# A change to a kernel

A Trainium2 kernel in raw Bass. Each change is traced through the code before it is run; then its result is given, and at the end why.

## The inputs

From the reference program:

~~~python
kernel_name = 'mk_xattn_ffn_d1_seqx_r8_b68cb5'
~~~

The reference program's inputs, by name, type and shape:

~~~text
x: float32 [8, 256, 128]
ctx_1024: float32 [8, 256, 128]
L0_xattn_W_Q: float32 [128, 128]
L0_xattn_W_K: float32 [128, 128]
L0_xattn_W_V: float32 [128, 128]
L0_xattn_W_O: float32 [128, 128]
L0_ffn_Wr: float32 [128, 8]
L0_ffn_br: float32 [8]
L0_ffn_W1: float32 [8, 128, 256]
L0_ffn_b1: float32 [8, 256]
L0_ffn_W2: float32 [8, 256, 128]
L0_ffn_b2: float32 [8, 128]
~~~

## The kernel

This version passes the check below. Parts that the changes do not touch are left out, as marked.

~~~python
from contextlib import ExitStack
import concourse.bass as bass
from concourse import mybir
F32 = mybir.dt.float32
F32R = mybir.dt.float32r
BF16 = mybir.dt.bfloat16
U32 = mybir.dt.uint32
I32 = mybir.dt.int32
ALU = mybir.AluOpType
ACT = mybir.ActivationFunctionType
AX = mybir.AxisListType
# ... lines 12 to 20 stand in the diff
    H, DH = 8, D // 8
    E = br.shape[0]
    HID = 2 * D
    TT = S // P
    NT = B * TT
    HC = HID // P
    PAIRS = H // 2
    UNITS = TT * TT
    HQ = H * P
    BANK = 512
# ... lines 31 to 35 left out
    group_of = {b: g for g, members in enumerate(GROUPS) for b in members}
    region = [len(members) * S for members in GROUPS]
    tiles = [2 * len(members) * TT + E - 1 for members in GROUPS]
    first_tile = [sum(tiles[:g]) for g in range(len(GROUPS))]
    MAXT = -(-max(tiles) // 4) * 4
    BUFS, Y_BUFS, H_BUFS = 6, 6, 3
    with ExitStack() as stack:
        def sb(name, shape, dt=F32):
            return stack.enter_context(nc.sbuf_tensor(name, shape, dt))
        def ps(name, shape, dt=F32):
            return stack.enter_context(nc.psum_tensor(name, shape, dt))
        def sem(name):
            return stack.enter_context(nc.semaphore(name))
        ident = sb("ident", [P, P])
        neg_ident = sb("neg_ident", [P, P], F32R)
# ... lines 51 to 56 stand in the diff
        e_row = [sb(f"e_row{g}", [P, E]) for g in range(len(GROUPS))]
        neg_half = sb("neg_half", [P, 2 * B])
        fill = sb("fill", [P, ROW])
        w_qkvo = sb("w_qkvo", [P, 4, D])
# ... lines 61 to 68 left out
        ln1_neg = sb("ln1_neg", [P, NT])
        ln1_off = sb("ln1_off", [P, NT])
        minus_one = sb("minus_one", [P, NT])
        xn = sb("xn", [P, 3, TT, D])
        xnT = sb("xnT", [P, S])
        q_parts = sb("q_parts", [P, 2, S], F32R)
# ... lines 75 to 81 stand in the diff
        e_sb = sb("e_sb", [P, UNITS, HQ])
        half_sum = sb("half_sum", [P, HQ // 2])
# ... lines 84 to 87 left out
        attn = sb("attn", [P, 2, TT, H, S])
        headsT = sb("headsT", [P, S])
        x1 = sb("x1", [P, NT, D])
        ln2_stats = sb("ln2_stats", [P, TT, 6])
        ln2_mv = sb("ln2_mv", [P, TT, 2])
        ln2_var = sb("ln2_var", [P, TT])
# ... lines 94 to 107 stand in the diff
        pos_f = sb("pos_f", [P, 2, TT])
        pos = sb("pos", [P, 2, NT], U32)
        xg = [nc.dram_tensor(f"xg{g}", (E * region[g], ROW), F32, kind="Internal").ap() for g in range(len(GROUPS))]
        ytok = nc.dram_tensor("ytok", (2 * B * S, D), F32, kind="Internal").ap()
# ... lines 112 to 146 left out
        post_ps = ps("post_ps", [P, BANK])
# ... lines 148 to 160 left out
        k_done, k_hi_made, k_lo_made = sem("k_done"), sem("k_hi_made"), sem("k_lo_made")
        q_spilled, k_spilled, k_spilled2 = sem("q_spilled"), sem("k_spilled"), sem("k_spilled2")
        k_stack_in, q_stack_in = [sem("k_stack_in0"), sem("k_stack_in1")], [sem("q_stack_in0"), sem("q_stack_in1")]
        v_done, v_taken = sem("v_done"), sem("v_taken")
        scores_done, max_made, shifted, exp_made = (
            sem("scores_done"), sem("max_made"), sem("shifted"), sem("exp_made"))
        sum_step = sem("sum_step")
        sum_made = [sem(f"sum_made{u}") for u in range(UNITS)]
# ... lines 169 to 174 stand in the diff
            sem("ln1_off_step"), sem("ln1_off_made"), sem("ln2_off_made"))
        k_low_done, q_low_done = sem("k_low_done"), sem("q_low_done")
        x1T_done, x1T_taken, logits_done, logits_made = (
            sem("x1T_done"), sem("x1T_taken"), sem("logits_done"), sem("logits_made"))
        router_step, chosen_made, rank_done, slot_made, slot_step, pos_made = (
            sem("router_step"), sem("chosen_made"), sem("rank_done"), sem("slot_made"), sem("slot_step"), sem("pos_made"))
        gap_made, count_made, table_step, where_done, where_made = (
            sem("gap_made"), sem("count_made"), sem("table_step"), sem("where_done"), sem("where_made"))
        table_made, dup_step, skip_made = sem("table_made"), sem("dup_step"), sem("skip_made")
        filled = [sem(f"filled{g}") for g in range(len(GROUPS))]
# ... lines 185 to 187 left out
        xg_done, xgT_taken, h_done, relu_made, y_done, ids_made, y_made = (
# ... lines 189 to 193 left out
        def wait(eng, semaphore, n):
            if n > 0:
                eng.wait_ge(semaphore, n)
        def group_end(b):
            return b == GROUPS[group_of[b]][-1]
# ... lines 199 to 201 left out
        def last_of_group(n):
            g, at = group_at(n)
            return first_tile[g] + tiles[g] - 1
        def steps_before(i):
            return sum(FFN_STEPS.get(j, 0) for j in range(i))
# ... lines 207 to 223 stand in the diff
            return h_ps[:, 0:P] if b < EARLY else e_rcp[:, u, :]
        def hidden(n):
            if roomy(n) and n % 2:
# ... lines 227 to 232 left out
        def y_ps(n):
            if roomy(n) and n % 2:
                return score_ps[:, 0, BANK:BANK + P]
            return xy_ps[:, 0:P]
        SLOTS = UNITS * B
        PERIODS = B + 2
        def pool_sums(n):
# ... lines 240 to 246 stand in the diff
        def _(sp):
            def spill_k(b):
                sp.wait_ge(k_hi_made, b + 1)
                sp.wait_ge(k_lo_made, b + 1)
                for part, spilled in enumerate((k_spilled, k_spilled2)):
                    src = k_parts[:, part, :].bitcast(F32).unsqueeze(1).to_broadcast([P, 2, S])
# ... lines 253 to 311 left out
            def copy_rows(b):
                sp.wait_ge(x1n_made, b + 1)
# ... lines 314 to 320 stand in the diff
                        spill_k(b + 2)
                    if u == 2:
                        load_k_stack(b + 2)
# ... lines 324 to 330 stand in the diff
                for m in range(loads_before(n), loads_before(n + 1)):
                    load_tile(m)
# ... lines 333 to 348 left out
            spill_q(1)
            load_k_stack(1)
# ... lines 351 to 357 stand in the diff
            for b in GROUPS[0]:
                load_y(b)
            for n in range(tiles[0] + 8, sum(tiles)):
                load_tile(n)
            for b in GROUPS[0]:
# ... lines 363 to 370 left out
        def _(pe):
# ... lines 372 to 387 left out
            def transpose_xn(b):
# ... lines 389 to 391 left out
                for t in range(TT):
                    mm = nc.tensor.transpose(kv_ps[:, t * P:(t + 1) * P], xn[:, b % 3, t, :], ident[:])
# ... lines 394 to 397 left out
            def project_v(b):
                pe.wait_ge(q_hi_made, max(b + 1, 2))
                pe.wait_ge(q_lo_made, max(b + 1, 2))
                wait(pe, v_taken, b)
                for t in range(TT):
                    mm = nc.tensor.matmul(kv_ps[:, t * P:(t + 1) * P], ctxT[:, b, t * P:(t + 1) * P],
                                          w_qkvo[:, 2, :], start=True, stop=True)
                mm.then_inc(v_done, 1)
            def scores(b, u):
                n, kt, qt = UNITS * b + u, u // TT, u % TT
# ... lines 408 to 411 left out
                for j in range(PAIRS):
                    mm = nc.tensor.matmul(
# ... lines 414 to 417 left out
            def subtract_max(b, u):
                pe.wait_ge(max_made, UNITS * b + u + 1)
                m4 = shift_m[:, u % 2, :].unsqueeze(1).to_broadcast([P, BANK // P, P])
                for half in range(2):
                    mm = nc.tensor.matmul(score_ps[:, u % 2, half * BANK:(half + 1) * BANK], neg_ident[:], m4,
                                          start=False, stop=True, skip_group_check=True)
                mm.then_inc(shifted, 1)
            def head_sum(b, u):
                if not 0 <= b < B or sum_by(b, u) != "pe":
# ... lines 427 to 432 stand in the diff
                mm.then_inc(sum_made[u], 1)
            def attend_values(b):
                pe.wait_ge(attn_made, UNITS * (b + 1))
                pe.wait_ge(v_taken, b + 1)
                wait(pe, slot_made, b)
                if b and group_end(b - 1):
                    pe.wait_ge(count_made, group_of[b - 1] + 1)
                for odd in range(2):
# ... lines 441 to 447 stand in the diff
            def project_out(b):
                pe.wait_ge(heads_taken, b + 1)
                for t in range(TT):
                    mm = nc.tensor.matmul(post_ps[:, t * P:(t + 1) * P], headsT[:, t * P:(t + 1) * P],
                                          w_qkvo[:, 3, :], start=True, stop=True)
                mm.then_inc(wo_done, 1)
            def transpose_x1(b):
                pe.wait_ge(x1_made, b + 1)
                pe.wait_ge(x1n_made, b + 1)
                for t in range(TT):
                    mm = nc.tensor.transpose(post_ps[:, t * P:(t + 1) * P], xrow[:, TT * b + t, 0, 0:D], ident[:])
                mm.then_inc(x1T_done, 1)
            def route(b):
                if b == 0:
                    pe.wait_ge(small_in, 32)
                pe.wait_ge(x1T_taken, b + 1)
                for t in range(TT):
                    mm = nc.tensor.matmul(post_ps[:, t * E:(t + 1) * E], x1T[:, t * P:(t + 1) * P], wr_sb[:],
                                          start=True, stop=True)
                mm.then_inc(logits_done, 1)
            def rank(b):
                g = group_of[b]
                if b == 0:
                    pe.wait_ge(pool_made, 1)
                pe.wait_ge(chosen_made, b + 1)
                at, head = TT * b, TT * GROUPS[g][0]
                nc.tensor.matmul(post_ps[:, 32:32 + TT * E], before[:], chosen[:, at:at + TT, :].rearrange("p t e -> p (t e)"),
                                 start=True, stop=False, skip_group_check=True)
                for t in range(head, at):
                    nc.tensor.matmul(post_ps[:, 32:32 + TT * E], ones[:], chosen[:, t:t + 1, :].to_broadcast([P, TT, E]),
                                     start=False, stop=False, skip_group_check=True)
                nc.tensor.matmul(post_ps[:, 32 + E:32 + 2 * E], ones[:], chosen[:, at, :], start=False, stop=True,
                                 skip_group_check=True).then_inc(rank_done, 1)
                if group_end(b):
                    pe.wait_ge(slot_made, b + 1)
                    for t in range(head, at + TT):
                        mm = nc.tensor.matmul(post_ps[:, 64:64 + E], ones[:], chosen[:, t, :], start=(t == head),
                                              stop=(t == at + TT - 1), skip_group_check=True)
                    mm.then_inc(rank_done, 1)
# ... lines 487 to 509 left out
            def expert_up(n):
                pe.wait_ge(wb_in[n % BUFS], 16 * (n // BUFS + 1))
                pe.wait_ge(xgT_taken, n + 1)
                pe.wait_ge(attn_made, UNITS * EARLY)
                wait(pe, relu_made, n - 1 if roomy(n) and roomy(n - 1) else n)
                for c in range(HC):
                    mm = nc.tensor.matmul(hidden(n)[:, c * P:(c + 1) * P], wb[:, n % BUFS, c * P:(c + 1) * P],
                                          xgT[:, n % 3, :], start=True, stop=True)
                mm.then_inc(h_done, 1)
# ... lines 519 to 525 stand in the diff
                mm.then_inc(y_done, 1)
            def place_table(g):
# ... lines 528 to 530 left out
                for c in range(3):
                    mm = nc.tensor.matmul(table_ps(g)[:, c * MAXT:(c + 1) * MAXT], where_f[:, c:c + 1].to_broadcast([P, P]),
                                          ident[:, 0:MAXT], start=True, stop=True)
                mm.then_inc(where_done, 1)
            def step(k):
                if tile_at(k, 0) is not None:
                    find_experts(tile_at(k, 0))
                    transpose_tile(tile_at(k, 0))
                if tile_at(k, 1) is not None:
                    expert_up(tile_at(k, 1))
                if tile_at(k, 2) is not None:
                    expert_down(tile_at(k, 2))
            def turn(n):
                b, u = divmod(n, UNITS)
                old, done, coming = b - 2, b - 1, b + 2
                if n == TABLE_TURNS[0]:
                    place_table(0)
                elif n == TABLE_TURNS[1]:
                    place_table(1)
                if u == 1:
                    if coming < B:
# ... lines 552 to 566 stand in the diff
                    if coming < B:
                        transpose_xn(coming)
# ... lines 569 to 590 stand in the diff
            project_k(0)
            transpose_xn(0)
# ... lines 593 to 596 left out
            scores(0, 0)
            scores(0, 1)
# ... lines 599 to 605 stand in the diff
        @block.scalar
        def _(act):
            def take(dst, src, done, b, made):
                act.wait_ge(done, b + 1)
                nc.scalar.activation(dst, src, ACT.Copy).then_inc(made, 1)
            def normalise(dst, src, off, rstd, t):
                return nc.scalar.activation(dst, src, ACT.Identity, bias=off[:, t:t + 1], scale=rstd[:, t:t + 1])
            def make_xn(b):
                act.wait_ge(ln1_off_made, 1 if b == 2 else 2)
                wait(act, xnT_done, b - 2)
                for t in range(TT * b, TT * b + TT):
# ... lines 617 to 622 stand in the diff
                op.then_inc(x1n_made, 1)
            def take_k_lo(b):
                act.wait_ge(k_low_done, b - 1)
                nc.scalar.activation(k_parts[:, 1, :], kv_ps[:, 0:S], ACT.Copy).then_inc(k_lo_made, 1)
            def take_q_lo(b):
                act.wait_ge(q_low_done, b - 1)
                nc.scalar.activation(q_parts[:, 1, :], kv_ps[:, 0:S], ACT.Copy).then_inc(q_lo_made, 1)
            def take_k_hi(b):
                wait(act, k_spilled, 16 * b)
                wait(act, k_spilled2, 16 * b)
                take(k_parts[:, 0, :], kv_ps[:, 0:S], k_done, b, k_hi_made)
            def take_xnT(b):
                wait(act, q_done, b)
                take(xnT[:], kv_ps[:, 0:S], xnT_done, b, xnT_taken)
            def take_q_hi(b):
# ... lines 638 to 647 stand in the diff
                act.wait_ge(shifted, n + 1)
                wait(act, attn_made, n - 3)
                nc.scalar.activation(e_sb[:, u, :], score_ps[:, u % 2, :], ACT.Exp, scale=SCALE).then_inc(exp_made, 1)
            def invert_sum(b, u):
# ... lines 652 to 654 left out
                nc.scalar.activation(log_sum[:, u, :], src, ACT.Ln).then_inc(log_made, 1)
# ... lines 656 to 658 left out
            def take_heads(b):
                wait(act, wo_done, b)
                take(headsT[:], post_ps[:, 0:S], av_done, b, heads_taken)
            def take_x1T(b):
                wait(act, logits_done, b)
                take(x1T[:], post_ps[:, 0:S], x1T_done, b, x1T_taken)
# ... lines 665 to 667 left out
            def relu(n):
                act.wait_ge(h_done, n + 1)
                wait(act, y_done, n - H_BUFS + 1)
# ... lines 671 to 674 left out
            def step(k):
                if tile_at(k, 0) is not None:
                    take_xgT(tile_at(k, 0))
# ... lines 678 to 684 stand in the diff
                b, u = divmod(n, UNITS)
# ... lines 686 to 714 stand in the diff
                    if coming < B:
                        take_q_hi(coming)
# ... lines 717 to 723 stand in the diff
            x_rows = x.rearrange("b (t p) d -> p (b t) d", p=P)
            act.dma_start(x_all[:, TT:2 * TT, :], x_rows[:, TT:2 * TT, :]).then_inc(x1_in, 16)
            act.dma_start(ctxT[:, 1, :], ctx_t[1]).then_inc(ctx_in[1], 16)
            act.dma_start(ctxT[:, 2, :], ctx_t[2]).then_inc(ctx_in[2], 16)
            act.dma_start(x_all[:, 2 * TT:NT, :], x_rows[:, 2 * TT:NT, :]).then_inc(x_in, 16)
            act.dma_start(wr_sb[:], wr).then_inc(small_in, 16)
            act.dma_start(br_sb[:], br.unsqueeze(0).to_broadcast([P, E])).then_inc(small_in, 16)
# ... lines 731 to 734 left out
            take_xnT(1)
            take_q_hi(1)
# ... lines 737 to 743 stand in the diff
            for k in range(tiles[0] + 2, sum(tiles) + 4):
                step(k)
        @block.vector
        def _(dve):
# ... lines 748 to 763 left out
            def add_residual(b):
                dve.wait_ge(wo_done, b + 1)
                nc.vector.tensor_tensor(x1[:, TT * b:TT * b + TT, :].rearrange("p t d -> p (t d)"), post_ps[:, 0:S],
                                        x_all[:, TT * b:TT * b + TT, :].rearrange("p t d -> p (t d)"),
                                        ALU.add).then_inc(x1_made, 1)
            def ln2(b):
                dve.wait_ge(x1_made, b + 1)
                for t in range(TT):
                    op = nc.vector.bn_stats(ln2_stats[:, t, :], x1[:, TT * b + t, :])
                op.then_inc(ln2_step, 1)
                dve.wait_ge(ln2_step, 2 * b + 1)
                for t in range(TT):
# ... lines 776 to 782 stand in the diff
                dve.wait_ge(q_hi_made, b + 1)
                nc.vector.tensor_tensor(q_parts[:, 1, :], kv_ps[:, 0:S], q_parts[:, 0, :].bitcast(F32),
                                        ALU.subtract).then_inc(q_lo_made, 1)
            def k_lo(b):
                wait(dve, k_spilled2, 16 * b)
                dve.wait_ge(k_hi_made, b + 1)
                nc.vector.tensor_tensor(k_parts[:, 1, :], kv_ps[:, 0:S], k_parts[:, 0, :].bitcast(F32),
                                        ALU.subtract).then_inc(k_lo_made, 1)
# ... lines 791 to 794 left out
            def head_sum(b, u):
                if sum_by(b, u) != "dve":
                    return
                dve.wait_ge(exp_made, UNITS * b + u + 1)
                nc.vector.tensor_reduce(e_sum[:, u, :], e_sb[:, u, :].rearrange("p (h q) -> p q h", h=H),
                                        AX.X, ALU.add).then_inc(sum_made[u], 1)
            def normalize(b, u):
                kt, qt = u // TT, u % TT
                dve.wait_ge(rcp_made, UNITS * b + u + 1)
                if u == 0:
                    wait(dve, av_done, b - 1)
                nc.vector.tensor_tensor(attn[:, b % 2, kt, :, qt * P:(qt + 1) * P],
                                        e_sb[:, u, :].rearrange("p (h q) -> p h q", h=H),
# ... lines 808 to 840 stand in the diff
                nc.vector.tensor_tensor(slot[:], post_ps[:, 32:32 + TT * E].rearrange("p (t e) -> p t e", e=E),
# ... lines 842 to 852 stand in the diff
                nc.vector.tensor_copy(count[:], post_ps[:, 64:64 + E]).then_inc(count_made, 1)
            def make_table(g):
                steps = iter(range(TABLE_STEPS * g + 1, TABLE_STEPS * (g + 1) + 1))
                def made(op):
                    op.then_inc(table_step, 1)
                    dve.wait_ge(table_step, next(steps))
# ... lines 859 to 889 left out
            def take_table(g):
                dve.wait_ge(where_done, g + 1)
                nc.vector.tensor_copy(where[g][:], table_ps(g)[:, 0:2 * MAXT].rearrange("p (c n) -> p c n", c=2)).then_inc(where_made, 1)
                nc.vector.tensor_scalar(is_dup[:], table_ps(g)[:, 2 * MAXT:3 * MAXT], row_no[:, 0:1], 0.0, ALU.add,
                                        ALU.is_lt).then_inc(dup_step, 1)
                dve.wait_ge(dup_step, g + 1)
                nc.vector.tensor_scalar(skip[g][:], is_dup[:], float(NOWHERE), None, ALU.mult).then_inc(skip_made, 1)
            def give_y(n):
# ... lines 898 to 900 left out
                wait(dve, y_sent[n % Y_BUFS], 16 * (n // Y_BUFS))
                dve.wait_ge(xt_in[n % BUFS], 16 * (n // BUFS + 1))
                nc.vector.tensor_tensor(ids[:, n % Y_BUFS:n % Y_BUFS + 1], xt[:, n % BUFS, D:D + 1].bitcast(U32), skip[g][:, at:at + 1],
                                        ALU.max).then_inc(ids_made, 1)
                dve.wait_ge(y_done, n + 1)
                nc.vector.tensor_tensor(y[:, n % Y_BUFS, :], y_ps(n), wb[:, n % BUFS, B2_AT:B2_AT + D], ALU.add).then_inc(y_made, 1)
# ... lines 907 to 912 stand in the diff
                nc.vector.tensor_scalar(gap_exp1[:, at], gap_exp[:, at], 1.0, None, ALU.add).then_inc(gate_step, 1)
                dve.wait_ge(gate_step, 2 * g + 1)
                nc.vector.reciprocal(gate1[:, at], gap_exp1[:, at]).then_inc(gate_step, 1)
                dve.wait_ge(gate_step, 2 * g + 2)
                nc.vector.tensor_tensor(gate2[:, at], gate1[:, at], gap_exp[:, at], ALU.mult).then_inc(gates_made, 1)
            def combine(b):
                g = group_of[b]
# ... lines 920 to 935 left out
            def turn(n):
                b, u = divmod(n, UNITS)
                old, done = b - 2, b - 1
                if 0 < n < SLOTS:
# ... lines 940 to 971 stand in the diff
            ln1(0, TT, 0)
# ... lines 973 to 976 left out
            nc.vector.tensor_scalar(neg_ident[:], ident[:], -1.0, None, ALU.mult).then_inc(neg_ident_made, 1)
# ... lines 978 to 981 left out
            nc.vector.memset(v_pad[:], 0.0).then_inc(v_zeroed, 1)
            q_lo(1)
# ... lines 984 to 990 stand in the diff
            make_gates(0)
            make_gates(1)
            for k, n in enumerate(range(tiles[0] + 8, sum(tiles))):
                if k % 2 == 0 and k // 2 < len(GROUPS[0]):
                    combine(GROUPS[0][k // 2])
# ... lines 996 to 999 left out
        def _(pool):
# ... lines 1001 to 1012 left out
            def head_sum(b, u):
                if sum_by(b, u) != "pool":
                    return
                at = 2 * pool_sums(UNITS * b + u)
                pool.wait_ge(exp_made, UNITS * b + u + 1)
                e = e_sb[:, u, :]
                nc.gpsimd.tensor_tensor(half_sum[:], e[:, 0:HQ // 2], e[:, HQ // 2:HQ], ALU.add).then_inc(sum_step, 1)
                pool.wait_ge(sum_step, at + 1)
                nc.gpsimd.tensor_tensor(quarter_sum[:], half_sum[:, 0:HQ // 4], half_sum[:, HQ // 4:HQ // 2],
                                        ALU.add).then_inc(sum_step, 1)
                pool.wait_ge(sum_step, at + 2)
                nc.gpsimd.tensor_tensor(e_sum[:, u, :], quarter_sum[:, 0:P], quarter_sum[:, P:2 * P],
                                        ALU.add).then_inc(sum_made[u], 1)
            def ln2_end(b):
                pool.wait_ge(ln2_var_made, b + 1)
                wait(pool, x1n_made, b)
                nc.gpsimd.tensor_tensor(ln2_rstd[:], ln2_var[:], neg_half[:, 0:TT], ALU.pow).then_inc(ln2_rstd_made, 1)
# ... lines 1030 to 1045 stand in the diff
            def send_y(n):
                pool.wait_ge(ids_made, n + 1)
                pool.wait_ge(y_made, n + 1)
                nc.gpsimd.indirect_dma_start(
                    ytok, bass.IndirectOffsetOnAxis(ap=ids[:, n % Y_BUFS:n % Y_BUFS + 1], axis=0), y[:, n % Y_BUFS, :], None,
                    bounds_check=2 * B * S - 1, oob_is_err=False).then_inc(y_sent[n % Y_BUFS], 16)
            def send_step(k):
                if tile_at(k, 2) is not None:
# ... lines 1054 to 1070 stand in the diff
            nc.gpsimd.memset(ident[:], 0.0).then_inc(ident_zeroed, 1)
            pool.wait_ge(ident_zeroed, 1)
            nc.gpsimd.affine_select(out=ident[:], in_=ident[:], compare_op=ALU.not_equal, fill=1.0, base=0,
                                    pattern=[[-1, P]], channel_multiplier=1).then_inc(ident_made, 1)
# ... lines 1075 to 1082 left out
            nc.gpsimd.affine_select(out=before[:], in_=ones[:], compare_op=ALU.is_gt, fill=0.0, base=0,
                                    pattern=[[1, P]], channel_multiplier=-1).then_inc(const_step, 1)
            nc.gpsimd.affine_select(out=tri[:], in_=tri[:], compare_op=ALU.is_ge, fill=0.0, base=0,
                                    pattern=[[1, E], [-1, E]], channel_multiplier=0).then_inc(const_step, 1)
            nc.gpsimd.iota(fill[:, D:D + 1].bitcast(I32), pattern=[[0, 1]], base=NOWHERE,
                           channel_multiplier=1).then_inc(const_step, 1)
            ln1_rest(2 * TT, 3 * TT, 2)
            ln1_rest(3 * TT, NT, 3)
            for n in range(2 * B):
                c, b = n // B, n % B
                op = nc.gpsimd.iota(xrow[:, TT * b:TT * b + TT, c, D].bitcast(I32), pattern=[[P, TT]],
                                    base=c * B * S + b * S, channel_multiplier=1)
# ... lines 1095 to 1100 stand in the diff
                nc.gpsimd.iota(e_row[g][:], pattern=[[region[g], E]], base=0, channel_multiplier=0,
                               allow_small_or_imprecise_dtypes=True)
# ... lines 1103 to 1109 stand in the diff
def kernel(x, ctx_1024, L0_xattn_W_Q, L0_xattn_W_K, L0_xattn_W_V, L0_xattn_W_O, L0_ffn_Wr, L0_ffn_br,
           L0_ffn_W1, L0_ffn_b1, L0_ffn_W2, L0_ffn_b2):
# ... lines 1112 to 1114 left out
    E, HID = L0_ffn_b1.shape
# ... lines 1116 to 1141 left out
~~~

## The check

Each version is built for the chip and then run in the instruction-level simulator with its race detector on. The run must end, and the outputs must be finite and agree with the reference within bounds. A version can fail by a data race, a semaphore race, a deadlock, NaN or inf, wrong values, a read of memory that it has not written, or a refusal by the build. The simulator fills memory that was never written with NaN and refuses most reads of bytes that still belong to an earlier tile. The race detector takes semaphore waits and drains, with what follows from them, as order. Queue order serves between TensorE's matmuls and transposes, except in the row-tile case below; on another engine it does not order a compute instruction's write after an earlier compute instruction's read, whatever the distance. It also counts as data races, when nothing orders them, two engines on one PSUM bank and 32-partition quadrant, reads included; two matmuls from different row tiles of one tiling mode into one bank and quadrant; and two Pool instructions in which different Q7 cores both read or both write the same 16 partitions, the cores being counted from each operand's start partition. A wait on an engine's compute instruction covers its earlier compute instructions. Most reads of SBUF or PSUM bytes last written under another tensor's name are refused, padding included.

## Change 1, to the kernel above

~~~diff
--- before.py
+++ after.py
@@ -12,9 +12,10 @@
 P = 128
 EPS = 1e-5
 GROUPS = ((0, 1, 2, 3), (4, 5, 6, 7))
-FFN_STEPS = {26: 2, 27: 2, 28: 2, 29: 2, 30: 2, 31: 2, 32: 2, 33: 2, 34: 1, 35: 1, 36: 2, 37: 2, 38: 2, 39: 1}
+FFN_STEPS = {27: 2, 29: 2, 31: 3, 32: 1, 33: 2, 34: 2, 35: 2, 36: 1, 37: 1, 38: 2, 39: 1, 40: 6}
 EARLY = 6
-HEAD_SUMS = (("pe", "pool", "pe", "pool"),) * EARLY + (("pool", "dve", "pool", "dve"),) * 2
+HEAD_SUMS = (("pool", "pe", "pool", "pe"),) * 8
+LATE_NORM = 5
 NOWHERE = 1 << 16
 def build(nc, x, ctx_t, w_attn, wr, br, w_experts, w2_experts, out):
     B, S, D = x.shape
@@ -51,6 +52,7 @@
         before = sb("before", [P, P], BF16)
         ones = sb("ones", [P, P], BF16)
         iota8 = sb("iota8", [P, E])
+        iota8_u = sb("iota8_u", [P, E], U32)
         row_no = sb("row_no", [P, 1])
         tri = sb("tri", [P, E, E])
         at_k = sb("at_k", [P, E])
@@ -75,7 +77,7 @@
         k_parts = sb("k_parts", [P, 2, S], F32R)
         k_stack = sb("k_stack", [P, 2, PAIRS, S], F32R)
         q_stack = sb("q_stack", [P, 2, PAIRS, 2, S], F32R)
-        v_pad = sb("v_pad", [P, 3, TT, H, 32])
+        v_pad = sb("v_pad", [P, 4, TT, H, 32])
         q_scratch = nc.dram_tensor("q_scratch", (2, P, 2, S), F32, kind="Internal").ap()
         k_scratch = nc.dram_tensor("k_scratch", (2, 2, P, 2, S), F32, kind="Internal").ap()
         shift_m = sb("shift_m", [P, 2, P], F32R)
@@ -94,14 +96,14 @@
         ln2_rstd = sb("ln2_rstd", [P, TT])
         ln2_neg = sb("ln2_neg", [P, TT])
         ln2_off = sb("ln2_off", [P, TT])
+        ln2_log = sb("ln2_log", [P, TT])
         xrow = sb("xrow", [P, NT, 2, ROW])
         x1T = sb("x1T", [P, S])
         logits = sb("logits", [P, TT, E])
-        top8 = sb("top8", [P, TT, 8])
+        top8 = sb("top8", [P, NT, 8])
         top8_at = sb("top8_at", [P, TT, 8], U32)
-        top2_at = sb("top2_at", [P, 2, TT])
         gap = sb("gap", [P, NT])
-        onehot = sb("onehot", [P, 2, TT, E])
+        onehot = sb("onehot", [P, 2, TT, E], BF16)
         chosen = sb("chosen", [P, NT, E], BF16)
         slot = sb("slot", [P, TT, E])
         slot_of = sb("slot_of", [P, 2, TT, E])
@@ -169,6 +171,7 @@
         log_made, rcp_made, attn_made = sem("log_made"), sem("rcp_made"), sem("attn_made")
         av_done, heads_taken, wo_done, x1_made = (
             sem("av_done"), sem("heads_taken"), sem("wo_done"), sem("x1_made"))
+        ln2_log_made = sem("ln2_log_made")
         ln2_step, ln2_var_made, ln2_neg_made, ln2_rstd_made, x1n_made, xrow_made = (
             sem("ln2_step"), sem("ln2_var_made"), sem("ln2_neg_made"), sem("ln2_rstd_made"), sem("x1n_made"), sem("xrow_made"))
         ln1_off_step, ln1_off_made, ln2_off_made = (
@@ -207,17 +210,19 @@
         def steps_in(i):
             return range(steps_before(i), steps_before(i + 1))
         FREE = tiles[0]
-        assert steps_before(UNITS * (B + 2)) == tiles[0] + 2
+        assert sum(FFN_STEPS.values()) == tiles[0] + 2
         def tile_at(step, lag):
             g = 0 if step < tiles[0] + 2 else 1
             at = step - lag - (tiles[0] + 2) * g
             return first_tile[g] + at if 0 <= at < tiles[g] else None
         def roomy(n):
             return n >= FREE
-        def mid_step(i):
-            return steps_in(i)[0:1]
-        def late_steps(i):
-            return steps_in(i)[1:]
+        def slot_of_step(k):
+            return next(i for i in sorted(FFN_STEPS) if k in steps_in(i))
+        def downs_before(i):
+            return max(0, min(tiles[0], steps_before(i) - 2))
+        def last_pe_sum(i):
+            return max(m for m in range(min(i, SLOTS)) if sum_by(m // UNITS, m % UNITS) == "pe")
         def sum_by(b, u):
             return HEAD_SUMS[b][u]
         def rcp_at(b, u):
@@ -240,7 +245,8 @@
             return sum(1 for k in range(n) if sum_by(k // UNITS, k % UNITS) == "pool")
         def table_ps(g):
             return kv_ps if g == 0 else post_ps
-        TABLE_TURNS = (UNITS * (GROUPS[0][-1] + 3), UNITS * (GROUPS[1][-1] + 2) + 3)
+        TURNS = UNITS * PERIODS + 2
+        TABLE_TURNS = (UNITS * (GROUPS[0][-1] + 3) + 2, UNITS * (GROUPS[1][-1] + 3))
         FIRST_LOADS = min(FFN_STEPS) - 1
         block = stack.enter_context(nc.Block())
         @block.sync
@@ -314,7 +320,7 @@
                 sp.dma_start(xrow[:, TT * b:TT * b + TT, 1, 0:D], xrow[:, TT * b:TT * b + TT, 0, 0:D]).then_inc(xrow_made, 16)
             def turn(n):
                 b, u = divmod(n, UNITS)
-                if u == 1 and 0 <= b - 2 < B:
+                if u == 2 and 0 <= b - 2 < B:
                     copy_rows(b - 2)
                 if b + 2 < B:
                     if u == 1:
@@ -324,7 +330,7 @@
                     if u == 3:
                         spill_q(b + 2)
                         load_q_stack(b + 2)
-                if n == UNITS:
+                if n == 2 * UNITS:
                     load_weights()
                 elif n == 3 * UNITS:
                     prefill(1)
@@ -351,7 +357,7 @@
             load_q_stack(1)
             sp.dma_start(ctxT[:, 3:B, :], ctx_t[3:B].rearrange("b d s -> d b s")).then_inc(ctx_rest_in, 16)
             prefill(0)
-            for n in range(UNITS * PERIODS + 1):
+            for n in range(TURNS):
                 turn(n)
             for n in range(tiles[0], tiles[0] + 8):
                 load_tile(n)
@@ -427,6 +433,7 @@
                     return
                 pe.wait_ge(exp_made, UNITS * b + u + 1)
                 wait(pe, log_made, UNITS * b + u - 1)
+                wait(pe, y_made, downs_before(UNITS * b + u + 1))
                 for h in range(H):
                     mm = nc.tensor.matmul(xy_ps[:, 0:P], ident[:], e_sb[:, u, h * P:(h + 1) * P],
                                           start=(h == 0), stop=(h == H - 1))
@@ -441,7 +448,7 @@
                     for kt in range(TT):
                         for g in range(PAIRS):
                             h = 2 * g + odd
-                            mm = nc.tensor.matmul(post_ps[32 * g:32 * g + 32, 0:S], v_pad[:, b % 3, kt, h, :],
+                            mm = nc.tensor.matmul(post_ps[32 * g:32 * g + 32, 0:S], v_pad[:, b % 4, kt, h, :],
                                                   attn[:, b % 2, kt, h, :], start=(odd == 0 and kt == 0),
                                                   stop=(odd == 1 and kt == TT - 1))
                 mm.then_inc(av_done, 1)
@@ -519,7 +526,8 @@
             def expert_down(n):
                 pe.wait_ge(relu_made, n + 1)
                 wait(pe, y_made, n - 1 if roomy(n) and roomy(n - 1) else n)
-                pe.wait_ge(log_made, UNITS * EARLY)
+                if not roomy(n):
+                    pe.wait_ge(log_made, last_pe_sum(slot_of_step(n + 2)) + 1)
                 for c in range(HC):
                     mm = nc.tensor.matmul(y_ps(n), hT[:, n % H_BUFS, c, :], weights(n, c),
                                           start=(c == 0), stop=(c == HC - 1))
@@ -552,15 +560,17 @@
                         low_k(coming)
                 elif u == 2:
                     if 0 <= old < B:
-                        rank(old)
+                        transpose_x1(old)
                 elif u == 3:
                     if coming < B:
                         low_q(coming)
+                    if 0 <= old < B:
+                        rank(old)
                 if n < SLOTS:
                     subtract_max(b, u)
                 if u == 0:
                     if 0 <= old < B:
-                        transpose_x1(old)
+                        project_out(old)
                     if coming < B:
                         project_k(coming)
                 elif u == 1:
@@ -569,22 +579,18 @@
                 elif u == 2:
                     if coming < B:
                         project_q(coming)
+                    if 0 <= old < B:
+                        route(old)
+                else:
+                    if coming < B:
+                        project_v(coming)
                     if 0 <= done < B:
                         attend_values(done)
-                else:
-                    if 0 <= done < B:
-                        project_out(done)
-                    if coming < B:
-                        project_v(coming)
                 if 0 < n <= SLOTS:
                     head_sum((n - 1) // UNITS, (n - 1) % UNITS)
-                for k in mid_step(n):
-                    step(k)
                 if n + 2 < SLOTS:
                     scores((n + 2) // UNITS, (n + 2) % UNITS)
-                if u == 0 and 0 <= old < B:
-                    route(old)
-                for k in late_steps(n):
+                for k in steps_in(n):
                     step(k)
             pe.wait_ge(ident_made, 1)
             pe.wait_ge(wq_in, 16)
@@ -599,7 +605,7 @@
             project_v(0)
             project_v(1)
             pe.wait_ge(neg_ident_made, 1)
-            for n in range(UNITS * PERIODS + 1):
+            for n in range(TURNS):
                 turn(n)
             for k in range(tiles[0] + 2, sum(tiles) + 4):
                 step(k)
@@ -617,6 +623,12 @@
                     op = normalise(xn[:, b % 3, t - TT * b, :], x_all[:, t, :], ln1_off, ln1_rstd, t)
                 op.then_inc(xn_made, 1)
             def make_x1n(b):
+                if b >= LATE_NORM:
+                    act.wait_ge(ln2_var_made, b + 1)
+                    nc.scalar.activation(ln2_log[:], ln2_var[:], ACT.Ln).then_inc(ln2_log_made, 1)
+                    act.wait_ge(ln2_log_made, b + 1 - LATE_NORM)
+                    nc.scalar.activation(ln2_rstd[:], ln2_log[:], ACT.Exp, scale=-0.5).then_inc(ln2_rstd_made, 1)
+                    return
                 act.wait_ge(ln2_off_made, b + 1)
                 for t in range(TT):
                     op = normalise(xrow[:, TT * b + t, 0, 0:D], x1[:, TT * b + t, :], ln2_off, ln2_rstd, t)
@@ -638,10 +650,10 @@
                 wait(act, q_spilled, 16 * b)
                 take(q_parts[:, 0, :], kv_ps[:, 0:S], q_done, b, q_hi_made)
             def take_v(b):
-                wait(act, av_done, b - 2)
+                wait(act, av_done, b - 3)
                 if b == 0:
                     act.wait_ge(v_zeroed, 1)
-                dst = v_pad[:, b % 3].rearrange("p k (j o) (a d) -> p (k j) (o a) d", o=2, d=DH)[:, :, 0:4:3, :]
+                dst = v_pad[:, b % 4].rearrange("p k (j o) (a d) -> p (k j) (o a) d", o=2, d=DH)[:, :, 0:4:3, :]
                 take(dst, kv_ps[:, 0:S].rearrange("p (n o d) -> p n o d", o=2, d=DH), v_done, b, v_taken)
             def exponentiate(b, u):
                 n = UNITS * b + u
@@ -678,7 +690,7 @@
                 if tile_at(k, 1) is not None:
                     relu(tile_at(k, 1))
             def gates_exp(g):
-                act.wait_ge(gap_made, GROUPS[g][-1] + 1)
+                act.wait_ge(gap_made, g + 1)
                 at = slice(TT * GROUPS[g][0], TT * GROUPS[g][-1] + TT)
                 nc.scalar.activation(gap_exp[:, at], gap[:, at], ACT.Exp).then_inc(gap_exp_made, 1)
             def turn(n):
@@ -686,29 +698,30 @@
                 old, done, coming = b - 2, b - 1, b + 2
                 if u == 0:
                     if 0 <= old < B:
-                        make_x1n(old)
+                        take_heads(old)
                 elif u == 1:
                     if coming < B:
                         take_k_lo(coming)
+                elif u == 2:
+                    if 0 <= old < B:
+                        take_x1T(old)
                 elif u == 3:
-                    if 0 <= done < B:
-                        take_heads(done)
                     if coming < B:
                         take_q_lo(coming)
                 if n < SLOTS:
                     exponentiate(b, u)
-                if u == 0 and 0 <= old < B:
-                    take_x1T(old)
                 if 2 <= n < SLOTS + 2:
                     invert_sum((n - 2) // UNITS, (n - 2) % UNITS)
-                for k in mid_step(n):
-                    step(k)
                 if u == 0:
                     if coming < B:
                         take_k_hi(coming)
                     if b + 3 < B:
                         make_xn(b + 3)
+                    if LATE_NORM <= old < B:
+                        make_x1n(old)
                 elif u == 1:
+                    if 0 <= old < LATE_NORM:
+                        make_x1n(old)
                     if coming < B:
                         take_xnT(coming)
                 elif u == 2:
@@ -717,7 +730,7 @@
                 else:
                     if coming < B:
                         take_v(coming)
-                for k in late_steps(n):
+                for k in steps_in(n):
                     step(k)
             act.dma_start(w_qkvo[:], w_attn).then_inc(wq_in, 16)
             nc.scalar.preload_act_table_set("natural_log_exp_and_others")
@@ -737,7 +750,7 @@
             make_xn(2)
             take_v(0)
             take_v(1)
-            for n in range(UNITS * PERIODS + 1):
+            for n in range(TURNS):
                 turn(n)
             gates_exp(0)
             gates_exp(1)
@@ -776,7 +789,7 @@
                     op = nc.vector.bn_aggr(ln2_mv[:, t, :], ln2_stats[:, t, :])
                 op.then_inc(ln2_step, 1)
                 dve.wait_ge(ln2_step, 2 * b + 2)
-                wait(dve, ln2_off_made, b)
+                wait(dve, x1n_made, b)
                 nc.vector.tensor_scalar(ln2_var[:], ln2_mv[:, :, 1], EPS, None, ALU.add).then_inc(ln2_var_made, 1)
                 nc.vector.tensor_scalar(ln2_neg[:], ln2_mv[:, :, 0], -1.0, None, ALU.mult).then_inc(ln2_neg_made, 1)
             def q_lo(b):
@@ -808,33 +821,33 @@
                                         rcp_at(b, u).unsqueeze(1).to_broadcast([P, H, P]),
                                         ALU.mult).then_inc(attn_made, 1)
             def choose_experts(b):
-                at = 5 * b
                 if b == 0:
                     dve.wait_ge(small_in, 32)
                     dve.wait_ge(pool_made, 1)
+                at, here = 3 * b, slice(TT * b, TT * b + TT)
                 dve.wait_ge(logits_done, b + 1)
                 nc.vector.tensor_tensor(logits[:], post_ps[:, 0:TT * E].rearrange("p (t e) -> p t e", e=E),
                                         br_sb[:].unsqueeze(1).to_broadcast([P, TT, E]), ALU.add).then_inc(logits_made, 1)
                 dve.wait_ge(logits_made, b + 1)
                 for t in range(TT):
-                    op = nc.vector.max(top8[:, t, :], logits[:, t, :])
+                    op = nc.vector.max(top8[:, TT * b + t, :], logits[:, t, :])
                 op.then_inc(router_step, 1)
                 dve.wait_ge(router_step, at + 1)
                 for t in range(TT):
-                    op = nc.vector.max_index(top8_at[:, t, :], top8[:, t, :], logits[:, t, :])
+                    op = nc.vector.max_index(top8_at[:, t, :], top8[:, TT * b + t, :], logits[:, t, :])
                 op.then_inc(router_step, 1)
-                nc.vector.tensor_tensor(gap[:, TT * b:TT * b + TT], top8[:, :, 1], top8[:, :, 0],
-                                        ALU.subtract).then_inc(gap_made, 1)
                 dve.wait_ge(router_step, at + 2)
-                nc.vector.tensor_copy(top2_at[:], top8_at[:, :, 0:2].rearrange("p t c -> p c t")).then_inc(router_step, 1)
+                nc.vector.tensor_tensor(onehot[:], iota8_u[:].unsqueeze(1).unsqueeze(1).to_broadcast([P, 2, TT, E]),
+                                        top8_at[:, :, 0:2].rearrange("p t c -> p c t").unsqueeze(3).to_broadcast([P, 2, TT, E]),
+                                        ALU.is_equal).then_inc(router_step, 1)
                 dve.wait_ge(router_step, at + 3)
-                for c in range(2):
-                    nc.vector.tensor_tensor(onehot[:, c], iota8[:].unsqueeze(1).to_broadcast([P, TT, E]),
-                                            top2_at[:, c, :].unsqueeze(2).to_broadcast([P, TT, E]),
-                                            ALU.is_equal).then_inc(router_step, 1)
-                dve.wait_ge(router_step, at + 5)
-                nc.vector.tensor_tensor(chosen[:, TT * b:TT * b + TT, :], onehot[:, 0], onehot[:, 1],
-                                        ALU.add).then_inc(chosen_made, 1)
+                nc.vector.tensor_tensor(chosen[:, here, :], onehot[:, 0], onehot[:, 1], ALU.add).then_inc(chosen_made, 1)
+            def make_x1n(b):
+                dve.wait_ge(ln2_rstd_made, b + 1)
+                for t in range(TT):
+                    op = nc.vector.tensor_scalar(xrow[:, TT * b + t, 0, 0:D], x1[:, TT * b + t, :], ln2_mv[:, t, 0:1],
+                                                 ln2_rstd[:, t:t + 1], ALU.subtract, ALU.mult)
+                op.then_inc(x1n_made, 1)
             def take_rank(b):
                 g = group_of[b]
                 dve.wait_ge(rank_done, b + 1 + sum(1 for c in range(b) if group_end(c)))
@@ -842,11 +855,11 @@
                                         e_row[g][:].unsqueeze(1).to_broadcast([P, TT, E]), ALU.add).then_inc(slot_made, 1)
             def place_rows(b):
                 dve.wait_ge(slot_made, b + 1)
-                for c in range(2):
-                    nc.vector.tensor_tensor(slot_of[:, c], onehot[:, c], slot[:], ALU.mult).then_inc(slot_step, 1)
-                dve.wait_ge(slot_step, 3 * b + 2)
+                nc.vector.tensor_tensor(slot_of[:], onehot[:], slot[:].unsqueeze(1).to_broadcast([P, 2, TT, E]),
+                                        ALU.mult).then_inc(slot_step, 1)
+                dve.wait_ge(slot_step, 2 * b + 1)
                 nc.vector.tensor_reduce(pos_f[:], slot_of[:], AX.X, ALU.add).then_inc(slot_step, 1)
-                dve.wait_ge(slot_step, 3 * b + 3)
+                dve.wait_ge(slot_step, 2 * b + 2)
                 nc.vector.tensor_copy(pos[:, :, TT * b:TT * b + TT], pos_f[:]).then_inc(pos_made, 1)
             def take_count(g):
                 dve.wait_ge(rank_done, GROUPS[g][-1] + 1 + g + 1)
@@ -907,6 +920,9 @@
             def give_step(k):
                 if tile_at(k, 2) is not None:
                     give_y(tile_at(k, 2))
+            def make_gap(g):
+                at = slice(TT * GROUPS[g][0], TT * GROUPS[g][-1] + TT)
+                nc.vector.tensor_tensor(gap[:, at], top8[:, at, 1], top8[:, at, 0], ALU.subtract).then_inc(gap_made, 1)
             def make_gates(g):
                 at = slice(TT * GROUPS[g][0], TT * GROUPS[g][-1] + TT)
                 dve.wait_ge(gap_exp_made, g + 1)
@@ -940,32 +956,32 @@
                     head_max(b, u)
                 if n == 1:
                     ln1(3 * TT, NT, 3)
-                if 0 < n <= SLOTS:
-                    head_sum((n - 1) // UNITS, (n - 1) % UNITS)
-                for k in late_steps(n - 1):
+                for k in steps_in(n - 1):
                     give_step(k)
-                if 3 <= n < SLOTS + 3:
-                    normalize((n - 3) // UNITS, (n - 3) % UNITS)
-                if u == 1 and 0 <= old < B:
-                    choose_experts(old)
-                if u == 2 and 0 <= old < B:
+                if u == 3 and 0 <= old < B:
                     take_rank(old)
-                    place_rows(old)
-                    if group_end(old):
-                        take_count(group_of[old])
-                    if old == GROUPS[1][-1]:
-                        make_table(1)
-                if u == 3 and 0 <= done < B:
-                    add_residual(done)
-                    ln2(done)
-                if n == TABLE_TURNS[0] - 1:
-                    make_table(0)
                 elif n == TABLE_TURNS[0]:
                     take_table(0)
                 elif n == TABLE_TURNS[1]:
                     take_table(1)
-                for k in mid_step(n):
-                    give_step(k)
+                if 3 <= n < SLOTS + 3:
+                    normalize((n - 3) // UNITS, (n - 3) % UNITS)
+                if u == 0 and 0 <= old < B:
+                    add_residual(old)
+                    ln2(old)
+                if u == 1 and LATE_NORM <= old < B:
+                    make_x1n(old)
+                if n == TABLE_TURNS[0] - 1:
+                    make_table(0)
+                if u == 2 and 0 <= old < B:
+                    choose_experts(old)
+                if u == 3 and 0 <= old < B:
+                    place_rows(old)
+                    if group_end(old):
+                        take_count(group_of[old])
+                        make_gap(group_of[old])
+                    if old == GROUPS[1][-1]:
+                        make_table(1)
             TABLE_STEPS = 14
             nc.vector.memset(q_stack[:, 0].bitcast(F32), 0.0).then_inc(q_zeroed[0], 1)
             dve.wait_ge(x0_in, 16)
@@ -984,7 +1000,7 @@
             dve.wait_ge(x_in, 16)
             ln1(2 * TT, 3 * TT, 2)
             head_max(0, 0)
-            for n in range(UNITS * PERIODS + 1):
+            for n in range(TURNS):
                 turn(n)
             for n in range(tiles[0], tiles[0] + 8):
                 give_y(n)
@@ -1030,16 +1046,14 @@
                 pool.wait_ge(ln2_rstd_made, b + 1)
                 pool.wait_ge(ln2_neg_made, b + 1)
                 nc.gpsimd.tensor_tensor(ln2_off[:], ln2_neg[:], ln2_rstd[:], ALU.mult).then_inc(ln2_off_made, 1)
-            def send_rows(b, t):
+            def send_rows(b):
                 g = group_of[b]
-                if t == 0:
-                    if b == GROUPS[g][0]:
-                        pool.wait_ge(filled[g], 16)
-                    pool.wait_ge(pos_made, b + 1)
-                    pool.wait_ge(x1n_made, b + 1)
-                    pool.wait_ge(xrow_made, 16 * (b + 1))
-                at = TT * b + t
-                for c in range(2):
+                if b == GROUPS[g][0]:
+                    pool.wait_ge(filled[g], 16)
+                pool.wait_ge(pos_made, b + 1)
+                pool.wait_ge(x1n_made, b + 1)
+                pool.wait_ge(xrow_made, 16 * (b + 1))
+                for at, c in [(t, c) for t in range(TT * b, TT * b + TT) for c in range(2)]:
                     nc.gpsimd.indirect_dma_start(
                         xg[g], bass.IndirectOffsetOnAxis(ap=pos[:, c, at:at + 1], axis=0), xrow[:, at, c, :], None,
                     ).then_inc(sent[g], 16)
@@ -1054,17 +1068,13 @@
                     send_y(tile_at(k, 2))
             def turn(n):
                 b, u = divmod(n, UNITS)
-                if u == 0 and 0 <= b - 2 < B:
+                if u == 0 and 0 <= b - 3 < B:
+                    send_rows(b - 3)
+                if u == 1 and 0 <= b - 2 < LATE_NORM:
                     ln2_end(b - 2)
                 if 0 < n <= SLOTS:
                     head_sum((n - 1) // UNITS, (n - 1) % UNITS)
-                if u == 3 and 0 <= b - 2 < B:
-                    send_rows(b - 2, 0)
-                if u == 0 and 0 <= b - 3 < B:
-                    send_rows(b - 3, 1)
-                for k in late_steps(n - 1):
-                    send_step(k)
-                for k in mid_step(n):
+                for k in steps_in(n - 1):
                     send_step(k)
             nc.gpsimd.memset(neg_half[:], -0.5).then_inc(neg_half_made, 1)
             nc.gpsimd.memset(minus_one[:], -1.0).then_inc(neg_half_made, 1)
@@ -1095,6 +1105,7 @@
             op.then_inc(ids_placed, 1)
             nc.gpsimd.iota(iota8[:], pattern=[[1, E]], base=0, channel_multiplier=0,
                            allow_small_or_imprecise_dtypes=True)
+            nc.gpsimd.iota(iota8_u[:].bitcast(I32), pattern=[[1, E]], base=0, channel_multiplier=0)
             nc.gpsimd.iota(at_k[:], pattern=[[P, E]], base=0, channel_multiplier=0,
                            allow_small_or_imprecise_dtypes=True)
             for g in range(len(GROUPS)):
@@ -1103,7 +1114,7 @@
             nc.gpsimd.iota(row_no[:], pattern=[[0, 1]], base=0, channel_multiplier=1,
                            allow_small_or_imprecise_dtypes=True).then_inc(pool_made, 1)
             pool.wait_ge(ids_placed, 1)
-            for n in range(UNITS * PERIODS + 1):
+            for n in range(TURNS):
                 turn(n)
             for n in range(tiles[0], sum(tiles)):
                 send_y(n)
~~~

### Trace

1. Hunks in order.
- Constants: `FFN_STEPS` re-slotted, `HEAD_SUMS` alternates pool/pe for all 8 batches, `LATE_NORM = 5`.
- Buffers: `iota8_u` added, `v_pad` 3 to 4 slots, `ln2_log` added, `top8` per NT, `top2_at` dropped, `onehot` BF16; semaphore `ln2_log_made`.
- Helpers `slot_of_step`, `downs_before`, `last_pe_sum`; `TURNS` = 42, `TABLE_TURNS` = (26, 40).
- SP: `copy_rows` at u=2, `load_weights` at n=8.
- PE: `head_sum` waits `y_made`; `expert_down` waits a computed `log_made`; turn reordered on `post_ps`.
- ACT: late `make_x1n` makes `ln2_rstd` by Ln and Exp; `take_v` modulo 4; turn reordered.
- DVE: router merged, `make_x1n`, `make_gap`, `place_rows` with two `slot_step` per batch, turn reordered.
- Pool: `send_rows` whole at u=0, `ln2_end` only for b<5, extra iota.

2. Sizes. UNITS is 4 and B is 8, so TT=2, SLOTS=32, PERIODS=10. The step values 2+2+3+1+2+2+2+1+1+2+1+6 sum to 25. With tiles[0] = 2*4*2+E-1, E=8 gives 23, and 23+2=25 meets the assertion. `v_pad` grows 2*8*32*4 = 2048 bytes and `top8` 448; the total cannot be formed because allocations are left out, and growth is small.

3. Does sharing `xy_ps[:, 0:P]` between late PE sums and `y_ps` race? Sum of unit i runs in PE turn i+1 before that turn's steps. `wait(pe, y_made, downs_before(UNITS * b + u + 1))` at turn 30 gives steps_before=4, so 2: tiles 0 and 1 from slot 29. At turn 32 it gives 7-2=5, tiles 0 to 4. These are exactly the downs already issued, so DVE's reads are finished before the sum. Successive PE sums are two units apart, and `wait(pe, log_made, UNITS * b + u - 1)` covers ACT's read of the previous one.

4. In the other direction, `expert_down` waits `last_pe_sum(slot_of_step(n + 2)) + 1`. Tile 0 is step 2, slot 29: last PE unit below 29 is 27, so log_made 28. Slot 31 gives unit 29; slots 32 and later give unit 31. So ACT's Ln has read the bank before any down writes it. Roomy tiles come after those waits on the PE queue.

5. Could that wait deadlock? ACT runs `invert_sum` of unit n-2 in turn n, before that turn's steps. Slot 29 needs unit 27, ACT turn 29: available. Slot 31 needs unit 29, turn 31. Slot 33 needs 31, turn 33. Slot 32 is the hard case: it needs unit 31, which ACT inverts only in turn 33. Slot 32 holds one step, k=7. PE has issued `transpose_tile(7)` and `expert_up(6)` before blocking in `expert_down(5)`, so ACT can finish its xgT copy and `relu(6)` and reach turn 33. Two steps there would have left ACT waiting on a later transpose; one does not.

6. DVE in turn 33 waits for that y_done before `normalize(30)`; does ACT's Ln of 31 need it? It needs the PE sum of turn 32 and exp 31, made earlier. No cycle. Slot 40's six steps are released tile by tile by DVE in turn 41, which `TURNS` = 42 includes; Pool sends them in turn 41 too.

7. `post_ps` per period: `project_out(old)` waits heads_taken (u=0); `transpose_x1` waits x1_made and x1n_made, so DVE's residual read is over; `route` waits x1T_taken; `rank` waits chosen_made, after the logits read; `attend_values(done)` waits slot_made and, after a group end, count_made. Each write is ordered after the other engine's read of that bank, as the Trainium skill's PSUM page asks by bank and quadrant. `place_table(1)` at turn 40 follows DVE's `take_count(1)` and `make_table(1)` at turn 39; its own waits are left out.

8. Turn progress: DVE normalises unit 4b+3 at turn 4b+6 (u=2), and PE attends at u=3. `take_rank` sits before `normalize` on DVE and needs only chosen_made from u=2. A group-end `rank` waits slot_made, which `take_rank` supplies from the first rank_done. No cycle.

9. Late norm: is `ln2_rstd_made` a semaphore race between Pool and ACT? `ln2(5)` waits x1n_made 5, which follows ACT's `make_x1n(4)`, which waits ln2_off_made 5, after Pool's fifth increment and its read of `ln2_rstd`. Only then comes ln2_var_made 6, which ACT awaits. x1n_made passes from ACT to DVE by the same chain.

10. `ln2_mv` is read by DVE `make_x1n(5)` and rewritten by `bn_aggr` of `ln2(6)` before the x1n_made wait. Is the write ordered? `ln2(6)` first waits ln2_step 13, raised by its own bn_stats, issued after `make_x1n(5)`; a wait covers earlier instructions, so it closes. `ln2_log` of b=6 is rewritten after ln2_var_made 7, itself after x1n_made 6 and so after the first Exp. Two fp32 pointer scalars share a dtype, which the Trainium skill's VectorE page requires. The arithmetic (x-mean)*exp(-0.5 ln var) is the same norm.

11. Router: three `router_step` per batch match `at = 3 * b` with waits +1, +2, +3. `iota8_u` is written on Pool before the row_no instruction that raises `pool_made`, and DVE waits `pool_made` at b=0. The compare holds values 0 to 7; the `onehot` operands have three free dimensions (2, TT, E). BF16 holds 0 and 1 exactly, and the product with fp32 `slot` is written to fp32 `slot_of`. The `slot_step` waits 2b+1 and 2b+2 match two increments, and they also cover the old reads of `onehot`, `slot` and `pos_f`.

12. `make_gap(g)` reads eight `top8` rows per group, all written behind waited router steps; `gap_made` g+1 matches ACT. `v_pad`: `take_v(b)` rewrites the slot of batch b-4 after av_done b-3, which is attend(b-4). At period p it writes p+2 and needs attend(p-2), issued one period earlier. The single memset covers all four slots.

13. Pool: `send_rows(b-3)` at u=0 waits pos_made, raised by DVE one turn before, x1n_made and xrow_made; row 7 goes at n=40. Pool's sums at u=0 and u=2 are ready for ACT's turn n+2. `e_sum[u]` is rewritten after exp_made, which follows attn_made of the unit four before and hence its Ln. SP's `copy_rows` at u=2 needs x1n_made from u=1. The bodies of `loads_before` and `load_tile` are left out.

14. No fault is found. The riskiest access is the PE sum in `xy_ps` beside FFN outputs; `wait(pe, y_made, downs_before(...))` and the `last_pe_sum` wait close it, and the single step in slot 32 keeps it live. What remains is unseen load scheduling and operand rules. The forecast is a pass.

Verdict before the run: it passes the check (chance of passing: 78 in 100).

### Result

The version passed the check.

## Why change 1 passed

A near version deadlocked:

~~~text
DeadlockException: Deadlock detected!
simulate(): machine quiescent with 7 timeline(s) still parked — deadlock:
  Core 0: PE waits for DVE, DVE waits for PE.
  Core 0: PE is stuck at I-2848 (EventSemaphore, just before kernel.py:532): y_made (Sem209) is 8 and must be >= 9. DVE I-5438 (TensorTensor, kernel.py:919) would add 1, but comes 3 instructions after I-5433, where DVE is stuck; 37 more instructions would add to it.
  Core 0: DVE is stuck at I-5433 (TensorTensor, kernel.py:854): rank_done (Sem174) is 7 and must be >= 8. PE I-2867 (Matmult, kernel.py:486) would add 1, but comes 10 instructions after I-2848, where PE is stuck; 2 more instructions would add to it.
[cut]
~~~

From that version to this one:

~~~diff
--- before.py
+++ after.py
@@ -921,7 +921,9 @@
                 if tile_at(k, 2) is not None:
                     give_y(tile_at(k, 2))
+            def make_gap(g):
+                at = slice(TT * GROUPS[g][0], TT * GROUPS[g][-1] + TT)
+                nc.vector.tensor_tensor(gap[:, at], top8[:, at, 1], top8[:, at, 0], ALU.subtract).then_inc(gap_made, 1)
             def make_gates(g):
                 at = slice(TT * GROUPS[g][0], TT * GROUPS[g][-1] + TT)
-                nc.vector.tensor_tensor(gap[:, at], top8[:, at, 1], top8[:, at, 0], ALU.subtract).then_inc(gap_made, 1)
                 dve.wait_ge(gap_exp_made, g + 1)
                 nc.vector.tensor_scalar(gap_exp1[:, at], gap_exp[:, at], 1.0, None, ALU.add).then_inc(gate_step, 1)
@@ -955,4 +957,6 @@
                 if n == 1:
                     ln1(3 * TT, NT, 3)
+                for k in steps_in(n - 1):
+                    give_step(k)
                 if u == 3 and 0 <= old < B:
                     take_rank(old)
@@ -961,6 +965,4 @@
                 elif n == TABLE_TURNS[1]:
                     take_table(1)
-                for k in steps_in(n - 1):
-                    give_step(k)
                 if 3 <= n < SLOTS + 3:
                     normalize((n - 3) // UNITS, (n - 3) % UNITS)
@@ -978,4 +980,5 @@
                     if group_end(old):
                         take_count(group_of[old])
+                        make_gap(group_of[old])
                     if old == GROUPS[1][-1]:
                         make_table(1)
~~~

The schedule could most easily have broken at turn 35. Slot 34 holds steps 10 and 11, so PE there issues `expert_down(8)` and `expert_down(9)`. The latter waits for `y_made` 9, that is, tile 8 given out by DVE. DVE gives slot 34's tiles only in turn 35, where `take_rank(6)` also stands. That call needs `rank_done` 6+1+1 = 8, and PE issues `rank(6)` in turn 35, behind `expert_down(9)`.

The near version ran `take_rank` before `for k in steps_in(n - 1): give_step(k)`. Its message shows this cycle: PE at `y_made` 8, needing 9, and DVE at `rank_done` 7, needing 8. The passing version puts the give-out loop first, so `y_made` reaches 9, PE gets to `rank(6)`, and DVE proceeds. Turn 39 has the same shape after slot 38's two steps. The rule comes from the code and the message: each engine's blocked wait holds up its later instructions.

The other difference matters too. ACT runs `gates_exp(0)` before the steps after its turns, and DVE calls `give_y` for eight tiles before `make_gates(0)`. With the gap inside `make_gates`, a second cycle there is likely (not run). `make_gap`, called in turns 23 and 39, prevents it.

On a chip. No chip run of this version is shown, and a pass in the simulator leaves that open.

The trace in hindsight. The forecast was right, but the ordering that the near version broke was not tested. Step 8 is false: `take_rank` "needs only chosen_made from u=2". In turn 35 it also needs PE to pass `expert_down(9)`, hence `y_made` 9 from DVE's own earlier loop. Its "No cycle" therefore holds for a reason that it did not give. Step 5 looked for cycles through `log_made`, and its slot 32 account stands on recount; the `y_made` cycle escaped it. Step 12 matched the `gap_made` count without placing `make_gap` against `gates_exp`. Steps 7 and 13 touch left-out lines. The pass settles the unseen loads and operand rules for the simulator and build only.

To carry over. When pipeline steps move to other turns, check for each engine whether a wait placed before its hand-back (here `take_rank` before `give_step`) depends on another engine that is still blocked on that hand-back, especially where one slot holds two steps.
